# A change to a kernel

A Trainium2 kernel in raw Bass. Each change is traced through the code before it is run; then its result is given, and at the end why.

## The inputs

From the reference program:

~~~python
kernel_name = 'mk_adaln_d1_jaxref_r4_48d38d'
~~~

The reference program's inputs, by name, type and shape:

~~~text
L0_attn_x: float32 [4, 1024, 256]
L0_attn_w_qkv: float32 [768, 256]
L0_attn_b_qkv: float32 [768]
L0_attn_w_o: float32 [256, 256]
L0_attn_b_o: float32 [256]
L0_ffn_gate_weight: float32 [32, 256]
L0_ffn_e_score_correction_bias: float32 [32]
L0_ffn_experts_gate_up: float32 [32, 256, 256]
L0_ffn_experts_down: float32 [32, 256, 128]
L0_ffn_shared_gate_w: float32 [256, 256]
L0_ffn_shared_up_w: float32 [256, 256]
L0_ffn_shared_down_w: float32 [256, 256]
L0_c: float32 [4, 256]
L0_wmod: float32 [256, 1536]
~~~

## The kernel

This version passes the check below. Parts that the changes do not touch are left out, as marked.

~~~python
import itertools
from contextlib import ExitStack
import concourse.bass as bass
from concourse import mybir
from concourse.alu_op_type import AluOpType as ALU
ACT = mybir.ActivationFunctionType
F32 = mybir.dt.float32
BF16 = mybir.dt.bfloat16
I32 = mybir.dt.int32
AX = mybir.AxisListType
P = 128
B, S, D = 4, 1024, 256
H, HD = 16, 16
T = B * S
KC = D // P
CH = 512
TPC = CH // P
CPB = S // CH
LN_EPS = 1e-5
HG = 4
NG = H // HG
KT = S // P
HALF = P // 2
TERMS = 3
QROWS = TERMS * HD
# ... lines 26 to 28 left out
E, TOPK = 32, 6
GROUPS, TOPG = 8, 4
EPG = E // GROUPS
INTER = 128
# ... lines 33 to 42 left out
QH = S // 512
# ... lines 44 to 46 left out
LAST = B * CPB - 1
# ... lines 48 to 63 left out
LATE = (3, 4, 5)
# ... lines 65 to 67 left out
def wait(eng, sem, value):
    if not isinstance(value, int) or value > 0:
        eng.wait_ge(sem, value)
# ... lines 71 to 100 left out
def load_group(sp, env, b, g, first=0, end=LOADS):
    n = 0
    for r in range(TERMS):
        for q_or_k, (rows, parts) in enumerate((((env.qa, env.qb), Q_PART), ((env.ka, env.kb), K_PART))):
            for x in range(2):
                for to, part in zip(rows, parts):
                    at = HALF * x + HD * r
# ... lines 108 to 116 left out
def projection_phase(nc, env):
# ... lines 118 to 120 left out
    WIDE = 4 * D
    SHARE = 5
    with ExitStack() as ctx:
        def sb(name, shape, dt):
            return ctx.enter_context(nc.sbuf_tensor(name, shape, dt))
# ... lines 126 to 147 left out
        psT = ctx.enter_context(nc.psum_tensor("psT", [P, KC, CH], F32))
        psQK = ctx.enter_context(nc.psum_tensor("psQK", [P, QKT, CH], F32))
        psV = ctx.enter_context(nc.psum_tensor("psV", [P, 2, 2, D], F32))
        (varied, std_ok, normed, turned, modulated, qk_done, p0_ok, r_ok, p1_ok, p2_ok, v_done, v_ok, ones_ok,
         ch) = (env.sem("proj_" + n) for n in (
# ... lines 153 to 169 left out
        def _(sp):
# ... lines 171 to 183 left out
            def fetch_queries_keys(c):
                if c == CPB:
                    sp.wait_ge(env.key_ones, 2 * NG)
                    for j in range(QKT):
                        sp.wait_ge(qk_stored[j], 16 * CPB)
                    for u in range(CPB):
                        sp.wait_ge(v_stored[u], 16 * NG)
# ... lines 191 to 205 left out
            for u in range(CPB):
                sp.wait_ge(v_stored[u], 16 * NG * B)
        @block.gpsimd
        def _(pool):
# ... lines 210 to 215 left out
            for h in range(NG):
                for x in range(2):
                    at = HALF * x + HALF // 2
                    wait(pool, env.key_ones, 2 * h + x)
                    g.memset(env.ka[h][at:at + HALF // 2], 1.0).then_inc(env.key_ones, 1)
# ... lines 221 to 228 left out
        def _(dve):
# ... lines 230 to 255 left out
            def rows_modulation():
                dve.wait_ge(rows_done, 1)
                nc.vector.tensor_copy(mod_rows[:].rearrange("b k d -> b (k d)"),
                                      psV[0:B].rearrange("b n i d -> b (n i d)")).then_inc(rows_ok, 1)
# ... lines 260 to 271 left out
            def values(c, b, u):
                if isinstance(c, int) and c == 0:
                    dve.wait_ge(bv_in, 16)
                for n in range(2):
                    dve.wait_ge(v_done, 2 * c + n + 1)
                    if n == 0:
                        wait(dve, v_stored[u], 16 * NG * b)
# ... lines 279 to 293 left out
            nc.vector.memset(vst[:, :, :, :, HD:2 * HD], 1.0).then_inc(ones_ok, 1)
# ... lines 295 to 300 left out
        def _(act):
# ... lines 302 to 304 left out
            def modulate(c, b, u):
                if isinstance(c, int) and c == 0:
                    act.wait_ge(chan_ok, 2)
                for k in range(KC):
# ... lines 309 to 311 left out
                    nc.scalar.activation(hT[:, u, k], psT[:, k], ACT.Identity, bias=env.modc[:, 0, k, bass.ds(b, 1)],
                                         scale=env.modc[:, 1, k, bass.ds(b, 1)]).then_inc(modulated, 1)
# ... lines 314 to 344 left out
        def _(pe):
            def turn(c, u):
                pe.wait_ge(normed, c + 1)
                wait(pe, modulated, KC * c)
                for k in range(KC):
                    for i in range(TPC):
                        mm = nc.tensor.transpose(psT[:, k, i * P:(i + 1) * P], xhat[:, u, i, k * P:(k + 1) * P],
                                                 env.ident[:])
                    mm.then_inc(turned, 1)
            def queries_keys(c, u):
                pe.wait_ge(modulated, KC * (c + 1))
                for j in range(QKT):
# ... lines 357 to 359 left out
                    for k in range(KC):
                        mm = nc.tensor.matmul(psQK[:, j], env.wqkv[:, j // KC, k, (j % KC) * P:(j % KC) * P + P],
                                              hT[:, u, k], start=(k == 0), stop=(k == KC - 1))
                    mm.then_inc(qk_done, 1)
            def modulation():
                pe.wait_ge(silu, 1)
                pe.wait_ge(wmod_c_in, 16)
                for n in range(2):
                    for m in range(KC):
                        for k in range(KC):
                            at = (n * KC + m) * B
# ... lines 371 to 381 left out
            def values(c, u):
                if isinstance(c, int) and c == 0:
                    pe.wait_ge(rows_ok, 1)
                for n in range(2):
                    wait(pe, v_ok, 2 * (c - 1) + n + 1)
                    for i in range(2):
                        for k in range(KC):
                            mm = nc.tensor.matmul(psV[:, n, i], hT[:, u, k, (2 * n + i) * P:(2 * n + i + 1) * P],
                                                  env.wqkv[:, 2, k, :], start=(k == 0), stop=(k == KC - 1))
                    mm.then_inc(v_done, 1)
# ... lines 392 to 422 left out
def project_half(pe, env, c, half, to):
# ... lines 424 to 427 left out
    for i in range(TPC // 2):
        at = (half * TPC // 2 + i) * P
        for m in range(KC):
            mm = env.nc.tensor.matmul(out[:, i], env.vals[:, m, at:at + P], env.wo_g[:, m], start=(m == 0),
                                      stop=(m == KC - 1))
    mm.then_inc(env.projected, 1)
def turn_half(pe, env, c, k, to):
    if k == 0:
        pe.wait_ge(env.h2_ok, c + 1)
    for i in range(TPC):
        mm = env.nc.tensor.transpose(to[:, i * P:(i + 1) * P], env.rows_of(c)[:, i, k * P:(k + 1) * P], env.ident[:])
    mm.then_inc(env.turned, 1)
def gate(pe, env, c, to):
    pe.wait_ge(env.h2T_ok, KC * (c + 1))
    for i in range(TPC):
        for k in range(KC):
            mm = env.nc.tensor.matmul(to[:, i * E:(i + 1) * E], env.h2T_of(c)[:, k, i * P:(i + 1) * P], env.gate_w[:, k],
                                      start=(k == 0), stop=(k == KC - 1))
    mm.then_inc(env.gated, 1)
def place(pe, env, c, to):
    pe.wait_ge(env.sel_ok, c + 1)
    t_ = env.nc.tensor
# ... lines 450 to 454 left out
    for i in range(TPC):
        mm = t_.matmul(to[:, TPC * E:(TPC + 1) * E], env.ones[:], env.sel[:, i], start=(i == 0), stop=(i == TPC - 1))
    mm.then_inc(env.placed, 1)
def turned_out(act, env, c, k, of):
    act.wait_ge(env.turned, KC * c + k + 1)
    if k == 0:
        wait(act, env.h2T_out, 16 * min(c, LAST - 1))
    env.nc.scalar.activation(env.h2T_of(c)[:, k], of, ACT.Copy).then_inc(env.h2T_ok, 1)
# ... lines 463 to 466 left out
def route_part(dve, env, chain, c, d, of):
# ... lines 468 to 489 left out
    elif d in (48, 52):
        half = (d - 48) // 4
        dve.wait_ge(env.projected, 2 * c + half + 1)
        dve.wait_ge(env.biased, c + 1)
        pair = slice(half * TPC // 2, (half + 1) * TPC // 2)
        v.tensor_tensor(env.x2[:, TPC * c + 2 * half:TPC * c + 2 * half + 2], of.rearrange("p (i d) -> p i d", i=2),
                        env.xin[:, pair], ALU.add).then_inc(env.x2_ok, 1)
# ... lines 497 to 545 left out
    elif d == 101 and c == LAST:
        dve.wait_ge(env.slot_read, LAST)
# ... lines 548 to 628 left out
def attention_phase(nc, env, block):
    PIECES = HG * (S // P) * 2
    HALF_PIECES = PIECES // QH
    COLS = HG * KT // QH
    PAIRS = HG // 2
    NGR = B * NG
    ALL = STEPS * NGR
    with ExitStack() as ctx:
        def sb(name, shape, dt):
            return ctx.enter_context(nc.sbuf_tensor(name, shape, dt))
        qa, qb, ka, kb, va = env.qa, env.qb, env.ka, env.kb, env.va
        probs = env.wide[:, GPART * NG:].rearrange("p (n h q) -> p n h q", n=2, h=HG)
        o_sb = sb("o_sb", [P, HD, S // HD], F32)
        den = sb("den", [HG * HD, S // HD], F32)
        inverse = sb("inverse", [HG * HD, S // HD], F32)
        spare_to = env.h2Ts[:, 0].rearrange("p k t -> p (k t)").bitcast(I32).rearrange("p (e f) -> p e f", e=E)
        piece_max = sb("piece_max", [P, QH, COLS, 2], F32)
        neg_max = sb("neg_max", [P, HG * KT], BF16)
        neg_max_t = sb("neg_max_t", [P, HG * KT], BF16)
        psE = ctx.enter_context(nc.psum_tensor("psE", [P, 2, 2, 512], F32))
        psM = ctx.enter_context(nc.psum_tensor("psM", [P, RING, 512], F32))
        psO = ctx.enter_context(nc.psum_tensor("psO", [P, 512], F32))
        (scored, exp_ok, summed, piece_done, piece_read, max_ready, max_stored, max_there, o_read,
         o_stored, den_in, divided, inv_stored, ch) = (
            env.sem("att_" + n) for n in ("scored", "exp_ok", "summed", "piece_done", "piece_read",
                                          "max_ready", "max_stored", "max_there", "o_read", "o_stored", "den_in", "divided", "inv_stored", "chain"))
        env.inv_stored = inv_stored
        env.exp_ok, env.summed, env.piece_read, env.o_read, env.o_stored = exp_ok, summed, piece_read, o_read, o_stored
        loaded = env.loaded
        pads_built, spare_in, const_in = (env.sem("att_" + n) for n in ("pads_built", "spare_in", "const_in"))
        env.max_stored = max_stored
        env.const_in = const_in
        env.spare_in = spare_in
        x_d = env.x.rearrange("(c i p) d -> c p i d", i=TPC, p=P)
        def piece_at(n):
# ... lines 664 to 677 left out
        def _(sp):
            def store_max(k):
                at = COLS * (k % QH)
                sp.wait_ge(max_ready, k + 1)
                for n in range(P // 32):
                    sp.dma_start(env.max_d[at:at + COLS, n], neg_max_t[32 * n + at:32 * n + at + COLS, :]
                                 ).then_inc(max_stored, 16)
            def load_max(k):
                group, qh = divmod(k, QH)
                g, each = group % NG, COLS // 2
                sp.wait_ge(max_stored, 4 * 16 * (k + 1))
                for x in range(2):
                    at = HALF * x + QROWS
                    sp.dma_start(qa[g][at:at + 1, :, qh * S // QH:(qh + 1) * S // QH],
                                 env.max_d[qh * COLS + x * each:qh * COLS + (x + 1) * each]
                                 .rearrange("(h q) n r -> h (q n r)", h=PAIRS).unsqueeze(0)).then_inc(max_there, 16)
            def put_max(k):
                store_max(k)
                load_max(k)
            def store(group):
                b, g = divmod(group, NG)
                sp.wait_ge(o_read, QH * (group + 1))
                for j in range(HG):
                    at = 2 * HD * j
                    sp.dma_start(env.den_d[b, g, j], o_sb[at + HD:at + HD + 1]).then_inc(o_stored, 16)
                for j in range(HG):
                    at = 2 * HD * j
                    sp.dma_start(env.o_d[b, g * HG + j].rearrange("r d a -> d r a"), o_sb[at:at + HD]
                                 ).then_inc(o_stored, 16)
            def load_sums(group):
                sp.wait_ge(o_stored, 16 * 2 * HG * (group + 1))
                sp.dma_start(den[:], env.den_d[group // NG, group % NG].rearrange("j r a -> (j r) a")).then_inc(den_in, 16)
            def store_inverse(group):
                b, g = divmod(group, NG)
                sp.wait_ge(divided, group + 1)
                sp.dma_start(env.inv_d[b, g * HG:(g + 1) * HG].rearrange("j r d a -> (j r) d a"),
                             inverse[:].unsqueeze(1).to_broadcast([HG * HD, HD, S // HD])).then_inc(inv_stored, 16)
# ... lines 715 to 724 left out
            def store_turned(c):
                sp.wait_ge(env.h2T_ok, KC * (c + 1))
# ... lines 727 to 737 left out
            def finish_values(group):
                c = group // 2
                store(group)
                load_sums(group)
                if group % 2:
                    wait(sp, env.projected, 2 * c)
                    wait(sp, env.h2_ok, c)
                    load_values(c, env.vals, env.o_d)
                if group + 1 < NGR:
                    store_max(2 * group + 3)
                store_inverse(group)
                if group + 1 < NGR:
                    load_max(2 * group + 3)
                if group % 2:
                    sp.wait_ge(inv_stored, 16 * 2 * (c + 1))
                    load_values(c, env.inv, env.inv_d)
            for group in range(NGR):
                c = group // 2 - 1
                if group:
                    finish_values(group - 1)
                    b, g = divmod(group - 1, NG)
                    sp.wait_ge(summed, STEPS * group)
                    if b < B - 1:
# ... lines 761 to 763 left out
                if group % 2 and 0 <= c < LAST - 1:
# ... lines 765 to 778 left out
        def _(pool):
# ... lines 780 to 850 left out
            def normalise(c):
# ... lines 852 to 859 left out
                g.tensor_tensor(env.rows_of(c)[:, :, 0:D], env.xhat[:],
                                env.modb[:, b, 1].unsqueeze(1).to_broadcast([P, TPC, D]), ALU.add).then_inc(env.h2_ok, 1)
# ... lines 862 to 897 left out
        def _(dve):
# ... lines 899 to 907 left out
            def finish(k):
# ... lines 909 to 912 left out
                wait(dve, max_stored, 4 * 16 * k)
                v.transpose(neg_max_t[:], neg_max[:]).then_inc(max_ready, 1)
            def divide(group):
                dve.wait_ge(den_in, 16 * (group + 1))
                wait(dve, inv_stored, 16 * group)
                v.reciprocal(inverse[:], den[:]).then_inc(divided, 1)
# ... lines 919 to 944 left out
            env.divide_last = lambda: divide(NGR - 1)
        @block.scalar
        def _(act):
            def copy_out(group, qh):
                act.wait_ge(summed, STEPS * group + KT * (qh + 1))
                if qh == 0:
                    wait(act, o_stored, 16 * 2 * HG * group)
                nc.scalar.activation(o_sb[:, :, qh * 32:(qh + 1) * 32], psO[:].rearrange("p (a r) -> p r a", r=HD),
                                     ACT.Copy).then_inc(o_read, 1)
            def beside(step, pair):
                c, w = chunk_at(step)
                if c >= 0 and pair == 1 and w in (TURN, TURN + 1):
                    turned_out(act, env, c, w - TURN, bank_of(c, w))
                if c >= 0 and pair == 1 and w == GATE:
                    half_scores(act, env, c, bank_of(c, w))
            for step in range(ALL):
                for pair in range(2):
                    act.wait_ge(scored, 2 * step + pair + 1)
                    if pair == 0:
                        wait(act, summed, step - 1)
                    nc.scalar.activation(probs[:, step % 2, 2 * pair:2 * pair + 2], psE[:, pair], ACT.Exp,
                                         scale=HD ** -0.5).then_inc(exp_ok, 1)
                    beside(step, pair)
# ... lines 968 to 974 left out
        def _(pe):
            def bank_free(user):
# ... lines 977 to 984 left out
                elif w in (TURN, TURN + 1):
                    pe.wait_ge(env.h2T_ok, KC * c + w - TURN + 1)
# ... lines 987 to 1000 left out
            def scores(step, g, s, pair):
                wait(pe, exp_ok, 2 * (step - 1) + pair + 1)
                qh, kt = s // KT, s % KT
                for q, k, rows in ((qa, ka, QROWS + 1), (qb, kb, QROWS)):
                    for x in (0, 1) if pair == 0 else (1, 0):
                        part = slice(HALF * x, HALF * x + rows)
                        mm = nc.tensor.matmul(psE[:, pair, x], k[g][part, pair, kt * P:(kt + 1) * P],
                                              q[g][part, pair, qh * 512:(qh + 1) * 512], start=(q is qa),
                                              stop=(q is qb))
                mm.then_inc(scored, 1)
            def weighted_values(step):
# ... lines 1012 to 1014 left out
                if kt == 0:
                    wait(pe, o_read, QH * group + qh)
                for h in range(HG):
                    x, pair = divmod(h, PAIRS)
                    mm = nc.tensor.matmul(psO[32 * h:32 * h + 32], va[g][:, kt, 32 * h:32 * h + 32],
                                          probs[:, s % 2, 2 * pair + x], start=(kt == 0), stop=(kt == KT - 1))
                mm.then_inc(summed, 1)
# ... lines 1022 to 1038 left out
            for step in range(ALL):
                group, s = divmod(step, STEPS)
                g = group % NG
                if s % KT == 0:
                    pe.wait_ge(max_there, 2 * 16 * (step // KT + 1))
                to, first = pieces_for(step)
                if to < NGR and first == 0:
                    pe.wait_ge(loaded[to % NG], 16 * LOADS * (to // NG + 1))
# ... lines 1047 to 1061 left out
def pad(eng, env, e):
    end = eng.value_load(env.pad_slot[0:1, bass.ds(e, 1)], min_val=0, max_val=LIST_ROWS - P)
    eng.dma_start(env.lists[bass.ds(end, P)], env.pad_row[:]).then_inc(env.pads_out, 16)
def scatter_chunk(nc, env, c, first=0, end=TPC * TOPK):
# ... lines 1066 to 1070 left out
def closing_phase(nc, env, block):
    SC = SHARED // P
    BANKS = 3
    ORDER = (LAST - 1, *(c for c in range(LAST - 1) if c not in LATE), LAST)
    END = len(ORDER) - 1
    EARLY_LISTS = 8
    STEPS_ALL = STEPS * B * NG
    with ExitStack() as ctx:
        def sb(name, shape, dt=F32):
            return ctx.enter_context(nc.sbuf_tensor(name, shape, dt))
        def ps(name, shape, dt=F32):
            return ctx.enter_context(nc.psum_tensor(name, shape, dt))
# ... lines 1083 to 1090 left out
        table = sb("table", [P, 2, 2], I32)
        total, need_f, need_cum = (sb(n, [P, E]) for n in ("total", "need_f", "need_cum"))
        need_i = sb("need_i", [P, E], I32)
        act_s = [env.act_s, env.h2T]
        h2Ts = env.h2Ts
        psGU = ps("psGU", [P, BANKS, CH])
        psX = ps("psX", [P, TPC, D])
        psT = ps("psT2", [P, KC, CH])
        psGP = ps("psGP", [P, (TPC + 1) * E])
        (gu_done, silu_ok, a_ok, y_done, y_read, wsd_ok, table_ok, ch) = (env.sem("rt_" + n) for n in (
            "gu_done", "silu_ok", "a_ok", "y_done", "y_read", "wsd_ok", "table_ok", "chain"))
        h2T_in = env.h2T_in
        env.y_read, env.table_ok, env.closing_chunks = y_read, table_ok, len(ORDER)
        env.closing_y_done = y_done
        env.early_lists = EARLY_LISTS
        env.closing_gu_done, env.late_in = gu_done, env.sem("rt_late_in")
        def turned_of(n):
            c = ORDER[n]
            return env.h2T_of(c) if c >= LAST - 1 else h2Ts[:, (n - 1) % 2]
        def batch_number(n):
            return sum(ORDER[i] // CPB != ORDER[i - 1] // CPB for i in range(1, n + 1))
        def first_of_batch(k):
            return [n for n in range(len(ORDER)) if batch_number(n) == k][0]
        def bank(n, m, side):
            return (2 * (SC * n + m) + side) % BANKS
        @block.sync
        def _(sp):
            sp.wait_ge(env.spare_in, 16 * (E + 1))
            sp.wait_ge(env.vals_in, 16 * VALS_LOADS * (LAST + 1))
            load_gate_up(sp, env, GU_PART * (NG - 1), E)
# ... lines 1121 to 1124 left out
        def _(pool):
            pool.wait_ge(env.routed, 1)
            scatter_chunk(nc, env, LAST, 0, EARLY_LISTS)
        @block.scalar
        def _(act):
# ... lines 1130 to 1134 left out
            def gate_shared(n, m):
# ... lines 1136 to 1138 left out
                a.activation(act_s[n % 2][:, m], psGU[:, bank(n, m, 0)], ACT.Silu).then_inc(silu_ok, 1)
# ... lines 1140 to 1142 left out
            act.wait_ge(env.h2T_out, 16 * (LAST - 1))
            fetch(3)
            gate_shared(2, 0)
            for k in range(KC):
                turned_out(act, env, LAST, k, psT[:, k])
            gate_shared(2, 1)
            gate_shared(3, 0)
            half_scores(act, env, LAST, psGP[:])
            gate_shared(3, 1)
            gate_shared(END, 0)
            act.wait_ge(table_ok, 1)
            for half in range(2):
                act.dma_start(env.table_d[half * P:(half + 1) * P], table[:, half]).then_inc(env.table_out, 16)
            gate_shared(END, 1)
            act.wait_ge(gu_done, 2 * SC * len(ORDER))
            act.dma_start(env.h2T_of(LAST), env.h2T_d[LATE[0]]).then_inc(env.late_in, 16)
        @block.vector
        def _(dve):
            v = nc.vector
            chain = Chain(dve, ch)
# ... lines 1163 to 1166 left out
            def scale_shared(k):
# ... lines 1168 to 1170 left out
                v.tensor_tensor(env.wsd_g[k % 2][:], env.wsd[:], bc(env.modb[:, ORDER[n] // CPB, 3].unsqueeze(1), KC, D),
                                ALU.mult).then_inc(wsd_ok, 1)
            def multiply_shared(n, m):
                dve.wait_ge(silu_ok, SC * n + m + 1)
                dve.wait_ge(gu_done, 2 * (SC * n + m) + 2)
                v.tensor_tensor(act_s[n % 2][:, m], psGU[:, bank(n, m, 1)], act_s[n % 2][:, m], ALU.mult
                                ).then_inc(a_ok, 1)
            def add_shared(n):
                c = ORDER[n]
                dve.wait_ge(y_done, n + 1)
                x2 = env.x2[:, TPC * c:TPC * (c + 1)]
                v.tensor_tensor(x2, psX[:], x2, ALU.add).then_inc(y_read, 1)
            def part(d, of=None):
                route_part(dve, env, steps, LAST, d, of)
            def normalise():
                dve.wait_ge(env.inverted, 1)
                dve.wait_ge(env.scattered[LAST % CPB], 16 * TPC * TOPK * (LAST // CPB))
                for i in range(TPC):
                    ins = v.tensor_scalar(env.xhat[:, i], env.x2[:, TPC * LAST + i], env.mean[:, i:i + 1],
                                          env.rstd[:, i:i + 1], ALU.subtract, ALU.mult)
                link(ins)
                link(v.tensor_tensor(env.xhat[:], env.xhat[:], bc(env.modb[:, B - 1, 2].unsqueeze(1), TPC, D), ALU.mult))
                v.tensor_tensor(env.last_rows[:, :, 0:D], env.xhat[:], bc(env.modb[:, B - 1, 1].unsqueeze(1), TPC, D),
                                ALU.add).then_inc(env.h2_ok, 1)
            def passed(out, ends):
                return v.tensor_tensor(out, bc(ends[:].unsqueeze(1).unsqueeze(1), 2, WORD, E),
                                       bc(env.tile_no[:].unsqueeze(3), 2, WORD, E), ALU.is_le)
            def sure_tiles():
                dve.wait_ge(env.placed_read, LAST)
                link(v.tensor_tensor(total[:], env.following[:, LAST % 2], env.list_at[:], ALU.subtract))
# ... lines 1201 to 1210 left out
                link(v.tensor_tensor(past_n[:], past[:, :, WORD - 1], bc(sure[:].unsqueeze(1), 2, E), ALU.mult))
                link(v.tensor_tensor(tile_e[:], tile_e[:], tile_w[:], ALU.add))
                link(v.tensor_reduce(tile_c[:], past_n[:], AX.X, ALU.add))
                link(v.tensor_tensor(tile_r[:], env.tile_no[:, :, WORD - 1], tile_c[:], ALU.subtract))
            scale_shared(0)
            for m in range(SC):
                multiply_shared(0, m)
            env.divide_last()
            dve.wait_ge(env.o_stored, 16 * 2 * HG * B * NG)
            sure_tiles()
            scale_shared(1)
            multiply_shared(1, 0)
            part(VALUES)
            add_shared(0)
            multiply_shared(1, 1)
            for d in range(VALUES + 1, 52):
                part(d, psT[:, 0])
            for d in range(52, 100):
                part(d, psT[:, 1])
# ... lines 1230 to 1241 left out
            dve.wait_ge(env.placed_read, LAST + 1)
# ... lines 1243 to 1267 left out
            with nc.allow_low_precision(reason="whole numbers below 2 ** 20"):
                v.tensor_reduce(table[:, :, 1], tile_w[:], AX.X, ALU.add).then_inc(table_ok, 1)
            scale_shared(3)
            for m in range(SC):
                multiply_shared(END, m)
            add_shared(3)
            add_shared(END)
        @block.tensor
        def _(pe):
            t_ = nc.tensor
            def shared_in(n, m, side):
                c = ORDER[n]
                if m == 0 and side == 0 and c < LAST - 1:
                    pe.wait_ge(h2T_in[(n - 1) % 2], 16 * ((n + 1) // 2))
                if m == 0 and side == 0 and c == LAST:
                    pe.wait_ge(env.h2T_ok, KC * (LAST + 1))
# ... lines 1284 to 1286 left out
                for k in range(KC):
                    mm = t_.matmul(psGU[:, bank(n, m, side)],
                                   env.wsg[:, k, side * SHARED + m * P:side * SHARED + (m + 1) * P], turned_of(n)[:, k],
                                   start=(k == 0), stop=(k == KC - 1))
                mm.then_inc(gu_done, 1)
            def shared_out(n):
                pe.wait_ge(wsd_ok, batch_number(n) + 1)
                pe.wait_ge(a_ok, SC * (n + 1))
                wait(pe, y_read, n)
                for i in range(TPC):
                    for m in range(SC):
                        mm = t_.matmul(psX[:, i], act_s[n % 2][:, m, i * P:(i + 1) * P],
                                       env.wsd_g[batch_number(n) % 2][:, m], start=(m == 0), stop=(m == SC - 1))
                mm.then_inc(y_done, 1)
            def rest_in(n):
                for m, side in ((0, 1), (1, 0), (1, 1)):
                    shared_in(n, m, side)
            pe.wait_ge(env.exp_ok, 2 * STEPS_ALL)
            shared_in(0, 0, 0)
            rest_in(0)
            shared_in(1, 0, 0)
            pe.wait_ge(env.piece_read, 2 * HG * KT * B * NG)
            pe.wait_ge(env.placed_read, LAST)
            shared_out(0)
            rest_in(1)
            for half in range(2):
                project_half(pe, env, LAST, half, psT[:, half])
# ... lines 1314 to 1317 left out
            for k in range(KC):
                turn_half(pe, env, LAST, k, psT[:, k])
            shared_in(2, 1, 1)
            shared_in(3, 0, 0)
            pe.wait_ge(env.o_read, QH * B * NG)
            gate(pe, env, LAST, psGP[:])
# ... lines 1324 to 1326 left out
            pe.wait_ge(env.bent_ok, LAST + 1)
# ... lines 1328 to 1334 left out
def expert_phase(nc, env, block):
# ... lines 1336 to 1340 left out
    with ExitStack() as ctx:
        def sb(name, shape, dt=F32):
            return ctx.enter_context(nc.sbuf_tensor(name, shape, dt))
        gu_w = env.gu_w
        down_w = env.down_w
        place = env.wo_g[0:1].rearrange("o k d -> o (k d)").bitcast(I32).rearrange("o (t n) -> o t n", n=2)
# ... lines 1347 to 1352 left out
        pair = env.places[:, 0:2].rearrange("p i k -> p (i k)").bitcast(I32).rearrange("p (u n) -> p u n", n=2)
        mark = env.lists_mark
        psX, psGU, psA, psY = (ctx.enter_context(nc.psum_tensor(n, [P, 2, 512], F32)) for n in (
# ... lines 1356 to 1361 left out
        env.landed = scattered
        env.x_ok, env.act_ok, env.a_ok, env.y_ok = x_ok, act_ok, a_ok, y_ok
        env.x_done, env.dest_ok = x_done, dest_ok
# ... lines 1365 to 1374 left out
        def experts(eng, carried=False):
            words = {}
            over = eng.alloc_register("word_over") if carried else None
            def expert(t, u, back):
                k, n = divmod(u - back + WORD - 1, WORD)
                if isinstance(t, int):
# ... lines 1381 to 1385 left out
                elif carried and k == DEEP // WORD and key[0] in ("round", 0):
                    eng.reg_load(over, place[0:1, bass.ds(t - u + WORD * k, 1), 1])
# ... lines 1388 to 1390 left out
                else:
                    words[key] = eng.value_load(place[0:1, bass.ds(t - u + WORD * k, 1), 1], min_val=0,
                                                max_val=(1 << EBITS * WORD) - 1)
                return (words[key] >> (EBITS * n)) & (E - 1)
            return expert
        @block.sync
        def _(sp):
            sp.wait_ge(env.pads_known, 1)
            for e in range(FIRST_PADS):
                pad(sp, env, e)
            sp.wait_ge(env.table_out, 16 * 2)
            sp.dma_start(place, env.table_d.unsqueeze(0)).then_inc(place_in, 16)
            sp.wait_ge(place_in, 16)
            for u in range(CPB):
                sp.wait_ge(env.scattered[u], 16 * TPC * TOPK * ((LAST - u + CPB - 1) // CPB))
            def body(t, u):
                if exists(t):
                    row = sp.value_load(place[0:1, bass.ds(t, 1), 0], min_val=0, max_val=LIST_ROWS - P)
                    wait(sp, x_done, t - DEEP + 1)
                    wait(sp, dest_ok, t - DEEP + 1)
                    sp.dma_start(rows[u], env.lists[bass.ds(row, P)]).then_inc(rows_in[u], 16)
            for s in range(DEEP):
                if s == TPC:
                    sp.wait_ge(env.closing_gu_done, 2 * 2 * (env.closing_chunks - 1))
# ... lines 1415 to 1430 left out
        def _(pe):
            expert = experts(pe, carried=True)
            def body(t, u):
                if u == 0 and exists(t - 1):
                    expert(t, u, 1)
                if exists(t):
                    wait_rows(pe, t, u)
                    wait(pe, x_ok, t - 1)
                    for k in range(KC):
                        mm = nc.tensor.transpose(psX[:, u % 2, k * P:(k + 1) * P], rows[u][:, k * P:(k + 1) * P],
                                                 env.ident[:])
                    mm.then_inc(x_done, 1)
                if exists(t - 1):
                    n = (u + 1) % 2
                    e = expert(t, u, 1)
                    pe.wait_ge(x_ok, t)
                    wait(pe, act_ok, t - 2)
                    for k in range(KC):
                        mm = nc.tensor.matmul(psGU[:, n, 0:2 * INTER], xT[:, n, k * P:(k + 1) * P],
                                              gu_w[:, bass.ds(e, 1), k].rearrange("p o n -> p (o n)"),
                                              start=(k == 0), stop=(k == KC - 1))
                    mm.then_inc(gu_done, 1)
# ... lines 1453 to 1458 left out
                if exists(t - 3):
                    n = (u + 1) % 2
                    e = expert(t, u, 3)
                    pe.wait_ge(a_ok, t - 2)
                    wait(pe, y_ok, t - 4)
                    nc.tensor.matmul(psY[:, n, 0:D], actT[:, n], down_w[:, bass.ds(e, 1)].rearrange("p o n -> p (o n)"),
                                     start=True, stop=True).then_inc(y_done, 1)
            def wait_rows(eng, t, u):
                eng.wait_ge(rows_in[u], 16 * (t // DEEP + 1) if isinstance(t, int) else (t - u) * (16 // DEEP) + 16)
            pe.wait_ge(place_in, 16)
            pe.wait_ge(env.gu_in, 16 * NG)
            pe.wait_ge(env.down_in, 16 * (E // DOWN_PART))
            pe.wait_ge(env.y_read, env.closing_chunks)
            over_steps(pe, body)
        @block.scalar
        def _(act):
            def body(t, u):
                if exists(t):
                    act.wait_ge(x_done, t + 1)
                    wait(act, gu_done, t - 1)
                    nc.scalar.activation(xT[:, u % 2], psX[:, u % 2, 0:D], ACT.Copy).then_inc(x_ok, 1)
# ... lines 1480 to 1486 left out
        def _(dve):
            expert = experts(dve)
            def body(t, u):
# ... lines 1490 to 1499 left out
                if exists(t):
# ... lines 1501 to 1504 left out
                    nc.vector.tensor_copy(pair[:, u].unsqueeze(2), both[:, :, bass.ds(e, 1)].bitcast(I32)
                                          ).then_inc(dest_ok, 1)
                if exists(t - 3):
                    dve.wait_ge(y_done, t - 2)
                    n = (u - 3) % DEEP
                    dve.wait_ge(dest_ok, t - 2)
                    nc.vector.tensor_scalar(y[:, n], psY[:, (u + 1) % 2, 0:D], pair[:, n, 0:1].bitcast(F32), None,
                                            ALU.mult).then_inc(y_ok, 1)
            def wait_round(eng, sem, t, u):
                wait(eng, sem, 16 * (t // DEEP) if isinstance(t, int) else (t - u) * (16 // DEEP))
            dve.wait_ge(place_in, 16)
            over_steps(dve, body)
        @block.gpsimd
        def _(pool):
            def send(done, n):
                pool.wait_ge(y_ok, done)
                pool.sem_inc(released, 1)
                nc.gpsimd.indirect_dma_start(
                    env.results[:, :], bass.IndirectOffsetOnAxis(ap=pair[:, n, 1:2], axis=0), y[:, n], None
                    ).then_inc(scattered[n], 16)
            def send_round(i, first):
                for k in range(DEEP):
                    send(DEEP * i + (k + first + 1 - DEEP), (first + k) % DEEP)
            lists = TPC * TOPK - env.early_lists
            first = TILES % DEEP
            unrolled = first + -(-(BETWEEN * lists - first) // DEEP) * DEEP
            for t in range(unrolled):
                send(t + 1, t % DEEP)
                if t % BETWEEN == 0 and t < BETWEEN * lists:
                    scatter_chunk(nc, env, LAST, env.early_lists + t // BETWEEN, env.early_lists + t // BETWEEN + 1)
# ... lines 1535 to 1538 left out
            for u in range(CPB):
                pool.wait_ge(env.scattered[u], 16 * B * TPC * TOPK)
# ... lines 1541 to 1544 left out
def combine_phase(nc, env, block):
    WIDE = 2
    NCH = T // P // WIDE
    BUFS = 4
    SUMS = 2
# ... lines 1550 to 1553 left out
    with ExitStack() as ctx:
        def sb(name, shape, dt=F32):
            return ctx.enter_context(nc.sbuf_tensor(name, shape, dt))
# ... lines 1557 to 1559 left out
        half = TOPK // 2
        added, halves_done, halves_read, ch = (env.sem("co_" + n) for n in ("added", "halves_done", "halves_read", "chain"))
        psS = ctx.enter_context(nc.psum_tensor("co_psS", [P, SUMS, WIDE, D], F32))
        six_in, stored = ([env.sem(f"co_{n}{u}") for u in range(BUFS)] for n in ("six_in", "stored"))
        (gu_done, silu_ok, a_ok, y_done, y_read, wsd_ok) = (env.sem("late_" + n) for n in (
            "gu_done", "silu_ok", "a_ok", "y_done", "y_read", "wsd_ok"))
        psGU = ctx.enter_context(nc.psum_tensor("late_psGU", [P, BANKS, CH], F32))
        psL = ctx.enter_context(nc.psum_tensor("late_psX", [P, TPC, D], F32))
        act_s = [env.act_s, env.h2T]
# ... lines 1569 to 1573 left out
        results = env.results[0:T * TOPK].rearrange("(c i p j) d -> c p i j d", i=WIDE, p=P, j=TOPK)
# ... lines 1575 to 1578 left out
        def _(sp):
            for u, landed in enumerate(env.landed):
                sp.wait_ge(landed, 16 * ((TILES - u + len(env.landed) - 1) // len(env.landed)))
            for n, c in enumerate(order):
                u = n % BUFS
                wait(sp, added, n - BUFS + 1)
                sp.dma_start(six[:, u], results[c]).then_inc(six_in[u], 16)
        @block.scalar
        def _(act):
            act.wait_ge(env.closing_y_done, env.closing_chunks)
# ... lines 1589 to 1592 left out
            def late_silu(k, m):
# ... lines 1594 to 1596 left out
                nc.scalar.activation(act_s[k % 2][:, m], psGU[:, bank(k, m, 0)], ACT.Silu).then_inc(silu_ok, 1)
# ... lines 1598 to 1608 left out
        def _(dve):
# ... lines 1610 to 1614 left out
            def multiply_late(k, m):
                dve.wait_ge(silu_ok, SC * k + m + 1)
                dve.wait_ge(gu_done, 2 * (SC * k + m) + 2)
                v.tensor_tensor(act_s[k % 2][:, m], psGU[:, bank(k, m, 1)], act_s[k % 2][:, m], ALU.mult).then_inc(a_ok, 1)
            def add_late(k):
                dve.wait_ge(y_done, k + 1)
                x2 = env.x2[:, TPC * LATE[k]:TPC * (LATE[k] + 1)]
                v.tensor_tensor(x2, psL[:], x2, ALU.add).then_inc(y_read, 1)
# ... lines 1623 to 1635 left out
            dve.wait_ge(env.closing_y_done, env.closing_chunks)
# ... lines 1637 to 1640 left out
            for n, c in enumerate(order):
                u, b = n % BUFS, c * WIDE * P // S
                beside(n)
                if c == late[0]:
                    dve.wait_ge(y_read, len(LATE))
# ... lines 1646 to 1649 left out
                v.tensor_tensor(six[:, u, :, half], six[:, u, :, half], psS[:, n % SUMS], ALU.add).then_inc(halves_read, 1)
# ... lines 1651 to 1657 left out
        def _(pe):
            def late_in(k, m, side):
# ... lines 1660 to 1664 left out
                for j in range(KC):
                    mm = nc.tensor.matmul(psGU[:, bank(k, m, side)],
                                          env.wsg[:, j, side * SHARED + m * P:side * SHARED + (m + 1) * P],
                                          turned_of[k][:, j], start=(j == 0), stop=(j == KC - 1))
                mm.then_inc(gu_done, 1)
            def late_out(k):
                pe.wait_ge(wsd_ok, 2)
                pe.wait_ge(a_ok, SC * (k + 1))
                wait(pe, y_read, k)
                for i in range(TPC):
                    for m in range(SC):
                        mm = nc.tensor.matmul(psL[:, i], act_s[k % 2][:, m, i * P:(i + 1) * P], wsd_of(k)[:, m],
                                              start=(m == 0), stop=(m == SC - 1))
                mm.then_inc(y_done, 1)
            def add_half(n):
# ... lines 1680 to 1682 left out
                for j in range(half):
                    mm = nc.tensor.matmul(psS[:, n % SUMS], env.ident[:], six[:, u, :, j], start=(j == 0), stop=(j == half - 1))
                mm.then_inc(halves_done, 1)
# ... lines 1686 to 1710 left out
def declare(nc, env, ctx):
    def sb(name, shape, dt):
        return ctx.enter_context(nc.sbuf_tensor(name, shape, dt))
    def dram(name, shape, dt):
        return nc.dram_tensor(name, shape, dt).ap()
    env.sem = lambda name: ctx.enter_context(nc.semaphore(name))
    env.wide = sb("wide", [P, E * KC * 2 * INTER + E * D], F32)
    env.qa, env.qb, env.ka, env.kb = ([env.wide[:, GPART * g + QPART * n:GPART * g + QPART * (n + 1)].bitcast(BF16)
                                       .rearrange("p (h t) -> p h t", h=HG // 2) for g in range(NG)] for n in range(4))
    env.va = [env.wide[:, GPART * g + 4 * QPART:GPART * (g + 1)].rearrange("p (k n) -> p k n", k=KT) for g in range(NG)]
    env.loaded = [env.sem(f"loaded{g}") for g in range(NG)]
    env.key_ones = env.sem("key_ones")
    env.ident = sb("ident", [P, P], F32)
    env.modc = sb("modc", [P, 2, KC, B], F32)
    env.modb = sb("modb", [P, B, 4, D], F32)
    env.mod_d = dram("modulation", (B, 4 * D), F32)
    env.qk_parts = dram("qk_parts", (2, 3, B, KC, P, S), BF16)
    env.v_d = dram("v_values", (B, NG, P, KT, HG * 2 * HD), F32)
    env.max_d = dram("maxima", (HG * KT, P // 32, 32), BF16)
    env.o_d = dram("o_sums", (B, H, HD, HD, S // HD), F32)
    env.inv_d = dram("inverse_sums", (B, H, HD, HD, S // HD), F32)
    env.den_d = dram("sums", (B, NG, HG, HD, S // HD), F32)
    env.h2T_d = dram("turned", (LAST - 1, P, KC, CH), F32)
    env.lists = dram("lists", (LIST_ROWS, ROW), F32)
    env.table_d = dram("tile_table", (2 * P, 2), I32)
    env.results = dram("results", (RES_ROWS, D), F32)
def declare_projection(nc, env, ctx):
    env.wqkv = ctx.enter_context(nc.sbuf_tensor("wqkv", [P, 3, KC, D], F32))
    env.bqk = ctx.enter_context(nc.sbuf_tensor("bqk", [P, 2, KC], F32))
    env.bv_bc = ctx.enter_context(nc.sbuf_tensor("bv_bc", [P, D], F32))
def declare_routing(nc, env, ctx):
    def sb(name, shape, dt=F32):
        return ctx.enter_context(nc.sbuf_tensor(name, shape, dt))
    for_sb = {"wo": [P, KC, D], "wsd": [P, KC, D], "bo_bc": [P, D], "gate_w": [P, KC, E], "ebias": [P, E],
              "wsg": [P, KC, 2 * SHARED], "pad_row": [P, ROW]}
    env.wo, env.wsd, env.bo_bc, env.gate_w, env.ebias, env.wsg, env.pad_row = (
        sb(name, shape) for name, shape in for_sb.items())
    env.nc = nc
    env.x2 = sb("x2", [P, T // P, D])
    env.gu_w = env.wide[:, 0:E * KC * 2 * INTER].rearrange("p (e k n) -> p e k n", e=E, k=KC)
    env.down_w = env.wide[:, E * KC * 2 * INTER:].rearrange("p (e n) -> p e n", e=E)
    env.rows, env.last_rows = (sb(n, [P, TPC, ROW]) for n in ("rows", "last_rows"))
    env.slot6 = sb("slot6", [P, 2, TPC, TOPK], I32)
    env.pad_slot = sb("pad_slot", [P, E], I32)
    env.lists_mark = sb("lists_mark", [P, 2])
    env.wo_g = sb("wo_g", [P, KC, D])
    env.bo_g = sb("bo_g", [P, D])
    env.vals_inv = sb("vals_inv", [P, 2, KC, CH])
    env.vals, env.inv = env.vals_inv[:, 0], env.vals_inv[:, 1]
    env.h2T = sb("h2T", [P, KC, CH])
    env.h2Ts = sb("h2Ts", [P, 2, KC, CH])
    env.act_s = sb("act_s", [P, SHARED // P, CH])
    env.h2T_in = [env.sem(f"rt_h2T_in{u}") for u in range(2)]
    env.xin = sb("xin2", [P, TPC, D])
    env.xhat = env.vals.rearrange("p k n -> p (k n)").rearrange("p (i d) -> p i d", i=TPC)
    env.stats = sb("stats2", [P, TPC, 6])
    env.mean, env.diff, env.var, env.minus_half, env.rstd, env.newton, env.wsum, env.wrec, env.tok6 = (
        sb(n, [P, TPC]) for n in ("mean2", "diff2", "var2", "minus_half", "rstd2", "newton2", "wsum", "wrec", "tok6"))
    env.guess = sb("guess", [P, TPC], I32)
    env.sc, env.sfc, env.chosen, env.rank = (sb(n, [P, TPC, E]) for n in ("sc", "sfc", "chosen", "rank"))
    env.slot = env.sfc
    env.bent = sb("bent", [P, TPC * E])
    env.masked, env.unmasked = (sb(n, [P, TPC, E + KEYS - TOPK]) for n in ("masked", "unmasked"))
    env.gmax, env.gleft = (sb(n, [P, TPC, GROUPS + KEYS - TOPG]) for n in ("gmax", "gleft"))
    env.gmask, env.top, env.gkeys, env.keys, env.places = (
        sb(n, [P, TPC, KEYS]) for n in ("gmask", "top", "gkeys", "keys", "places"))
    env.sel = sb("sel", [P, TPC, E], BF16)
    env.following = sb("following", [P, 2, E])
    env.list_at, env.ones_e = (sb(n, [P, E]) for n in ("list_at", "ones_e"))
    env.pad_at = sb("pad_at", [P, 1])
    env.before, env.ones = (sb(n, [P, P], BF16) for n in ("before", "ones"))
    env.tile_no = sb("tile_no", [P, 2, WORD])
    env.shift_w = sb("shift_w", [P, WORD])
    env.scattered = [env.sem(f"scattered{u}") for u in range(CPB)]
# ... lines 1785 to 1787 left out
     env.down_in, env.pads_known, env.pads_out, env.table_out, env.sfc_ok, env.wrec_ok, env.slot_ok, env.slot_read) = (
# ... lines 1789 to 1793 left out
    env.h2T_of = lambda c: env.h2T[:] if c < LAST else env.xin[:].rearrange("p i d -> p (i d)").rearrange("p (k t) -> p k t", k=KC)
    env.rows_of = lambda c: env.last_rows if c % 2 else env.rows
    env.slot6_of = lambda c: env.slot6[:, c % 2]
def declare_closing(nc, env, ctx):
    env.wsd_g = [env.wo, ctx.enter_context(nc.sbuf_tensor("wsd_g", [P, KC, D], F32))]
# ... lines 1799 to 1841 left out
    env = Env()
    env.x, env.cT, env.wmod, env.wqkvT = aps["x"], aps["cT"], aps["wmod"], aps["wqkvT"]
    env.bqk_d, env.bv_d, env.woT, env.bo_d = aps["bqk_d"], aps["bv_d"], aps["woT"], aps["bo_d"]
    env.gateT, env.ebias_d, env.wsgT, env.wsdT = aps["gateT"], aps["ebias_d"], aps["wsgT"], aps["wsdT"]
    env.guT, env.downT = aps["guT"], aps["downT"]
    env.out = nc.dram_tensor("out_0_dram", (T, D), F32, kind="ExternalOutput").ap()
# ... lines 1848 to 1851 left out
~~~

## The check

Each version is built for the chip and then run in the instruction-level simulator with its race detector on. The run must end, and the outputs must be finite and agree with the reference within bounds. A version can fail by a data race, a semaphore race, a deadlock, NaN or inf, wrong values, a read of memory that it has not written, or a refusal by the build. The simulator fills memory that was never written with NaN and refuses most reads of bytes that still belong to an earlier tile.

## Change 1, to the kernel above

~~~diff
--- before.py
+++ after.py
@@ -1520,7 +1520,7 @@
                 pool.wait_ge(y_ok, done)
                 pool.sem_inc(released, 1)
                 nc.gpsimd.indirect_dma_start(
-                    env.results[:, :], bass.IndirectOffsetOnAxis(ap=pair[:, n, 1:2], axis=0), y[:, n], None
+                    env.results[:, :], bass.IndirectOffsetOnAxis(ap=pair[:, n, 1:2], axis=0), y[:, n], None, compute_op=ALU.add
                     ).then_inc(scattered[n], 16)
             def send_round(i, first):
                 for k in range(DEEP):
~~~

### Trace

1. One hunk, in `send` of the expert phase's `@block.gpsimd`. The `indirect_dma_start` from `y[:, n]` to `env.results[:, :]` gains `compute_op=ALU.add`. It touches DRAM `results` (RES_ROWS by D, F32), SBUF `y` slot n, the indices `pair[:, n, 1:2]`, and `scattered[n]`. No PSUM bank, shape, index or semaphore count changes.

2. Is the operand legal? The DMA is issued from `nc.gpsimd`. The Trainium skill's DMA page ties per-element accumulate to SWDGE, so this is the right queue. `env.results = dram("results", (RES_ROWS, D), F32)` matches the F32 result that `tensor_scalar(y[:, n], psY[...], pair[:, n, 0:1].bitcast(F32), None, ALU.mult)` writes, read as D columns, so the printed lines show no cast. The keyword goes onto an ordinary indirect scatter with an output offset. No refusal follows from these lines.

3. Do the counts still close? Trip t=0 runs `send(1, 0)`: `wait_ge(y_ok, 1)`, `sem_inc(released, 1)`, then the DMA with `then_inc(scattered[0], 16)`. Trip t=1 runs `send(2, 1 % DEEP)`. A later round runs `send(DEEP * i + (k + first + 1 - DEEP), (first + k) % DEEP)`, and the last one has the same form. One increment of 16 per DMA remains, so the combine's wait `16 * ((TILES - u + len(env.landed) - 1) // len(env.landed))` is met as before. Neither a hang nor a changed increment comes from the hunk.

4. Who orders the source? `y[:, n]` is written with `.then_inc(y_ok, 1)` after `dve.wait_ge(y_done, t - 2)`. Pool waits `y_ok >= done` before it issues. Reuse of the slot depends on Vector waits among omitted lines, but the accumulate reads `y` over the same interval, up to the same completion count. The source side is unchanged.

5. What is new on the destination? A plain scatter only writes a row. The DMA page says that an accumulate reads its destination and writes it later. So for row r named by `pair[p, n, 1]`, the result becomes old `results[r]` plus `y[p, n]`. The question is who wrote the old `results[r]`.

6. The name `results` is searched in the printed code. `declare` allocates it with `dram("results", ...)`, which takes no initial value and is neither an input nor an output. `send` is the printed writer. `combine_phase` is the printed reader: `env.results[0:T * TOPK].rearrange(...)`, then `sp.dma_start(six[:, u], results[c])`. No printed line clears the tensor. In the passing version each row needs only one plain write per token and choice, so clearing was not needed. Omitted lines cannot be inspected.

7. First trip by hand: t=0, n=0, 128 partitions. Each real row r below T * TOPK = 4096 * 6 = 24576 is touched for the first time by its own scatter. The old value is the fill of never-written memory, which is NaN. NaN + `y[p, 0]` is NaN and lands in r. A middle trip addresses other real rows with the same result. If some row were hit twice, its second addition would start from NaN as well.

8. Does anything filter it? After `landed`, the sync queue loads `six[:, u]` from `results[c]`. PE then runs `matmul(psS[:, n % SUMS], env.ident[:], six[:, u, :, j], ...)` over `half = 3` of the six parts, and Vector adds `psS` to the other half. A sum with NaN remains NaN, and in an identity matmul zero times NaN is NaN too. The token's output is therefore not finite.

9. Could a race come first? Several scatters may be in flight, one per slot of `DEEP`, with no wait between them. Real rows are one per token and choice, hence disjoint. Padding entries may share spare rows between 24576 and RES_ROWS; the page warns that overlapping accumulates lose additions. The lines that give the padding its index are omitted, and the plain version already had overlapping writes there if any existed. A report remains possible, not shown.

10. Ranking: the read of uninitialised `results` is met on the first scatter on every schedule. It could be classed as a read of unwritten memory, yet its effect in this simulator is a NaN in the data, since the fill is NaN. A race over shared spare rows is only possible. The forecast is NaN, carried from the accumulate into `results` and on to the output.

Verdict before the run: it produces NaN or inf (chance of passing: 5 in 100).

### Result

The version produced NaN or inf.

~~~text
NonfiniteError: results has 393216 nan elements, 100%
~~~

## Trying a fix

Step 7 found this fault. The message's 393216 elements are one combine chunk of `results`, WIDE * P * TOPK * D = 2 * 128 * 6 * 256, all NaN. A repair can zero `results` before the first accumulating `send`; `o_sb` is idle until `copy_out(0, 0)` and can supply the zeros.

~~~diff
--- before.py
+++ after.py
@@ -660,4 +660,6 @@
         env.const_in = const_in
         env.spare_in = spare_in
+        zeros_ready, env.results_zero = env.sem("att_zeros_ready"), env.sem("att_results_zero")
+        env.zero_count = 16 * (1 + len(range(T * TOPK, RES_ROWS, P)))
         x_d = env.x.rearrange("(c i p) d -> c p i d", i=TPC, p=P)
         def piece_at(n):
@@ -677,4 +679,12 @@
         @block.sync
         def _(sp):
+            sp.wait_ge(zeros_ready, 1)
+            zeros = o_sb[:].rearrange("p a r -> p (a r)")
+            repeats = T * TOPK * D // (P * S)
+            sp.dma_start(env.results[0:T * TOPK].rearrange("(p n j) d -> p n (j d)", p=P, n=repeats),
+                         zeros.unsqueeze(1).to_broadcast([P, repeats, S])).then_inc(env.results_zero, 16)
+            for at in range(T * TOPK, RES_ROWS, P):
+                count = min(P, RES_ROWS - at)
+                sp.dma_start(env.results[at:at + count], zeros[0:count, 0:D]).then_inc(env.results_zero, 16)
             def store_max(k):
                 at = COLS * (k % QH)
@@ -906,4 +916,5 @@
                 v.tensor_reduce(piece_max[:, qh, (x * PAIRS + h) * KT // QH + qt, kh:kh + 1], bank_of("piece", PIECES * group + n),
                                 AX.X, ALU.max, negate=True).then_inc(piece_read, 1)
+            nc.vector.memset(o_sb[:], 0.0).then_inc(zeros_ready, 1)
             def finish(k):
                 part = piece_max[:, k % QH]
@@ -950,4 +961,5 @@
                 if qh == 0:
                     wait(act, o_stored, 16 * 2 * HG * group)
+                    act.wait_ge(env.results_zero, env.zero_count)
                 nc.scalar.activation(o_sb[:, :, qh * 32:(qh + 1) * 32], psO[:].rearrange("p (a r) -> p r a", r=HD),
                                      ACT.Copy).then_inc(o_read, 1)
@@ -1526,4 +1538,5 @@
                 for k in range(DEEP):
                     send(DEEP * i + (k + first + 1 - DEEP), (first + k) % DEEP)
+            pool.wait_ge(env.results_zero, env.zero_count)
             lists = TPC * TOPK - env.early_lists
             first = TILES % DEEP
~~~

The zero DMAs write P * 48 * S = T * TOPK * D elements plus the spare rows. Scalar overwrites `o_sb` and Pool accumulates only after their full count, so real rows become zero plus `y`. No SBUF space is added, only two semaphores. Remaining risks are a row scattered twice by left-out tile logic, a race on shared spare rows, and `o_sb` bytes still in use when the attention phase begins. Chance of passing: 77 in 100.

The patched version passed the check.

The pass confirms that clearing `results` before the first `send` removes the NaN; the patched version was not run on a chip. The patch cures the fault and keeps the accumulate. It adds ordering: `copy_out` and `send` now wait for the zero DMAs, and the sync queue first waits for `zeros_ready`. No run tested the spare-row loop or the waits alone. That `o_sb` is free when the attention phase begins was a guess at left-out lines.

## Why change 1 failed

The deciding rule comes from the Trainium skill's DMA page: an accumulate reads its destination and writes it later. `dram("results", (RES_ROWS, D), F32)` gives no initial value, and before the change the plain overwrite in `send` protected these lines, since it never read the old contents. The NaN fill is the check's. A chip would be harmed too: the sum would take in whatever DRAM held, and would be wrong unless that happened to be zero (not run).

The trace in hindsight. The forecast was right. Steps 5 to 7 decided it, by asking who wrote the old `results[r]` and finding no writer.

Step 8 is loose in "Vector adds `psS` to the other half": the printed line adds `psS` to `six[:, u, :, half]`, with `half = 3`, one of the six slots. Whether that slot then holds the sum of the other half rests on left-out lines.

Step 9's "with no wait between them" is too broad: `send` waits on `y_ok` before each scatter. What the printed `send` lacks is a wait for the completion of an earlier scatter.

Step 10's "on to the output" was not shown, since the message names `results`.

Step 4's slot reuse and step 9's padding indices rest on left-out lines. The failing run settles that nothing cleared the rows read. The patched version still has the accumulating scatter and passed, so the check reported no race on the spare rows; whether padding entries share such rows stays open.

To carry over. When a plain scatter into a DRAM tensor is changed to an accumulating one, check who initialises every destination row that is read later, before its first accumulate, because the accumulate reads the old contents.
